# A change to a kernel

A Trainium2 kernel in raw Bass. Each change is traced through the code before it is run; then its result is given, and at the end why.

## The inputs

From the reference program:

~~~python
kernel_name = 'mk_seq_preln_d2_jaxref_r8_b31a83'
~~~

The reference program's inputs, by name, type and shape:

~~~text
L0_attn_x: float32 [16, 256, 128]
L0_attn_Wqkv: float32 [128, 384]
L0_attn_bqkv: float32 [384]
L0_attn_Wout: float32 [128, 128]
L0_attn_bout: float32 [128]
L0_ffn_wf: float32 [128, 128]
L0_ffn_uf: float32 [128, 128]
L0_ffn_bf: float32 [128]
L0_ffn_wi: float32 [128, 128]
L0_ffn_ui: float32 [128, 128]
L0_ffn_bi: float32 [128]
L0_ffn_wc: float32 [128, 128]
L0_ffn_uc: float32 [128, 128]
L0_ffn_bc: float32 [128]
L0_ffn_wo: float32 [128, 128]
L0_ffn_uo: float32 [128, 128]
L0_ffn_bo: float32 [128]
L0_ffn_in_c: float32 [128]
L1_attn_w_qkv: float32 [384, 128]
L1_attn_w_out: float32 [128, 128]
L1_ffn_Wr: float32 [128, 16]
L1_ffn_br: float32 [16]
L1_ffn_W1: float32 [16, 128, 256]
L1_ffn_b1: float32 [16, 256]
L1_ffn_W2: float32 [16, 256, 128]
L1_ffn_b2: float32 [16, 128]
~~~

## The kernel

This version passes the check below. Parts that the changes do not touch are left out, as marked.

~~~python
from contextlib import ExitStack
import concourse.bass as bass
from concourse import mybir
F32 = mybir.dt.float32
BF16 = mybir.dt.bfloat16
I32 = mybir.dt.int32
U32 = mybir.dt.uint32
ALU = mybir.AluOpType
ACT = mybir.ActivationFunctionType
AX = mybir.AxisListType
P = 128
B = 16
S = 256
D = 128
H = 16
HD = D // H
TT = S // P
EPS = 1e-5
NG = 4
SIDES = 2
SLOT = 16
WEIGHED_IN = {3: (0, 1), 5: (2, 3), 7: (4, 5)}
RING = 3
PARTS = 3
HALF = 2
ROWS = 64
MAX_ROW = ROWS - PARTS
# ... lines 28 to 33 stand in the diff
IDLE_AT_END = 10
IDLE_IN_FILL = {-1: 14}
TWO_ONES = 1.0 + 0x3F80 / 2 ** 23
class Signal:
    def __init__(self, nc, ctx, name, per=1):
        self.sem = ctx.enter_context(nc.semaphore(name))
        self.per = per
    def at(self, b, part=None):
        value = b * self.per + (self.per if part is None else part)
        assert not isinstance(value, int) or value > 0
        return value
    def due(self, b, part=None):
        value = b * self.per + (self.per if part is None else part)
        return not isinstance(value, int) or value > 0
def steady(eng, t):
    eng.nop(nofuse=True)
def both_tokens(X, b):
# ... lines 51 to 113 left out
def attention_and_recurrence(nc, ctx, t, out_dbg=None):
    def sb(name, shape, dt=F32):
        return ctx.enter_context(nc.sbuf_tensor(name, shape, dt))
    def sig(name, per=1):
        return Signal(nc, ctx, name, per)
    with ExitStack() as scope:
# ... lines 120 to 123 left out
        X, XN2T, state, carry = t["X"], t["XN2T"], t["state"], t["carry"]
# ... lines 125 to 129 left out
        gates_w, gates_u, gates_uh = tmp("gates_w", [P, 3, D]), tmp("gates_u", [P, 3, D]), tmp("gates_uh", [P, 3, D])
        gates_b, gates_bh = tmp("gates_b", [P, 3]), tmp("gates_bh", [P, 3])
# ... lines 132 to 140 left out
        QS = [tmp(f"QS_{r}", [P, H // HALF, S], BF16) for r in range(RING)]
        KS = [tmp(f"KS_{r}", [P, H // HALF, S], BF16) for r in range(RING)]
        V = [tmp(f"V_{r}", [P, TT, H, 32]) for r in range(RING)]
        negmax = [tmp(f"negmax_{r}", [P, TT, HALF, H // HALF]) for r in range(RING)]
# ... lines 145 to 147 left out
        probs = [tmp(f"probs_{r}", [P, HALF, 2, S]) for r in range(4)]
        OT = [tmp(f"OT_{r}", [P, SIDES, S]) for r in range(RING)]
# ... lines 150 to 154 left out
        xn2T = tmp("xn2T", [P, S])
        gate = tmp("gate", [P, 2, S])
        carried = tmp("carried", [P, 2, S])
        p_exp = psum("p_exp", 1024)
        p_small = psum("p_small", 1024)
        p_tok, p_cell = p_small[:, 0:512], p_small[:, 512:1024]
        p_max = psum("p_max", 1024)
        p_out = psum("p_out")
        p_misc = psum("p_misc")
        scratch = [nc.dram_tensor(f"scratch_{r}", [2, PRODUCTS, HD, H * S], BF16).ap() for r in range(RING)]
# ... lines 165 to 171 left out
        fill_set = [sig(f"stack_set{r}", 2) for r in range(RING)]
        stats_a, root_a, norm_a = sig("stats_a"), sig("root_a", ROOT_STEPS), sig("norm_a", 2)
        xnT_p, xnT_s = sig("xnT_p"), sig("xnT_s")
        qk_p, qk_s = sig("qk_p"), sig("qk_s", 2)
        v_p, v_s = sig("v_p"), sig("v_s")
        split = sig("split", 4)
        parts_out = sig("parts_out", 16 * 6)
        stack_in = sig("stack_in", 16 * 2 * HALF)
        max_p, max_s = sig("max_p", UNITS), sig("max_s", UNITS)
        msplit = sig("msplit", 4)
        maxT_p, maxT_s = sig("maxT_p"), sig("maxT_s")
        maxrow_out, maxrow_in = sig("maxrow_out", 16), sig("maxrow_in", 16 * HALF)
        score_p, prob_s, pv_p = sig("score_p", 8), sig("prob_s", 8), sig("pv_p", 8)
        OT_s = sig("OT_s", SIDES)
        xb_s = sig("xb_s")
        OQ_p, rz_s, on_s = sig("OQ_p"), sig("rz_s"), sig("on_s")
        onT_p, onT_s = sig("onT_p"), sig("onT_s")
# ... lines 189 to 195 stand in the diff
        LAST = B + 5
        PEEL = 6
        def pipeline(eng, iteration):
            rounds = (B - 2 - PEEL) // RING
            for n in range(-2, PEEL):
                iteration(n, n % RING)
            with eng.Fori(0, rounds, 1) as k:
                for c in range(RING):
                    iteration(k * RING + (PEEL + c), (PEEL + c) % RING)
            for n in range(PEEL + rounds * RING, LAST):
                iteration(n, n % RING)
        def active(n, lag):
            return not isinstance(n, int) or 0 <= n - lag < B
        def at(n, first):
            return isinstance(n, int) and n == first
        def load_bias(eng, dims):
            for d in dims:
                eng.dma_start(bqk[d * H:(d + 1) * H, :], t["bqk"].rearrange("(h v d) j -> d v h j", v=HALF, d=HD)[d]).then_inc(qk_w_in.sem, 16)
# ... lines 214 to 216 left out
        last_gates = [p_misc, p_max, p_out]
        block = scope.enter_context(nc.Block())
        @block.sync
        def _(sp):
# ... lines 221 to 227 left out
            def iteration(n, r):
# ... lines 229 to 231 left out
                def write_parts(b, q, step, pieces):
                    sp.wait_ge(split.sem, split.at(b, step))
                    to = scratch[q].rearrange("j s d (h t) -> j (d h) s t", t=S)
                    for side, i, lo, hi in pieces:
                        source = part[:, 1, i:i + hi - lo, :] if side else part[:, 0, i:i + 1, :].broadcast_to([P, hi - lo, S])
                        sp.dma_start(to[side][:, lo:hi, :], source).then_inc(parts_out.sem, 16)
# ... lines 238 to 242 left out
                if active(n, 1):
                    sp.wait_ge(maxT_s.sem, maxT_s.at(n - 1))
# ... lines 245 to 248 left out
                if active(n, 1):
# ... lines 250 to 252 left out
                    for u in range(HALF):
                        row = u * ROWS + MAX_ROW
                        sp.dma_start(QS[q][row:row + PARTS, :, :], max_rows[:, u * H // HALF:(u + 1) * H // HALF, :]).then_inc(maxrow_in.sem, 16)
                if active(n, -1):
# ... lines 257 to 262 left out
                    for side, stack in ((1, KS[q]), (0, QS[q])):
                        rows = scratch[q][side].rearrange("s d c -> (s d) c")
                        for u in range(HALF):
                            sp.dma_start(stack[u * ROWS:u * ROWS + PRODUCTS * HD, :, :], rows[:, u * H // HALF * S:(u + 1) * H // HALF * S])\
                                .then_inc(stack_in.sem, 16)
                if at(n, 1):
                    sp.dma_start(X[:, 20:2 * B, :].rearrange("p (b i) d -> p b (i d)", i=TT), xv[:, 10:B, :]).then_inc(x_in[0].sem, 16)
                    sp.dma_start(gates_w[:, :, :], t["gates_w"]).then_inc(w_in.sem, 16)
# ... lines 271 to 276 left out
        def _(pool):
            identity(pool, t)
            def setup():
                pool.memset(zeros[:, :], 0.0).then_inc(setup_done.sem, 1)
                pool.wait_ge(w_in.sem, w_in.at(0))
                pool.tensor_scalar(gates_uh[:, :, :], gates_u[:, :, :], 0.5, None, ALU.mult).then_inc(setup_done.sem, 1)
                pool.tensor_scalar(gates_bh[:, :], gates_b[:, :], 0.5, None, ALU.mult).then_inc(setup_done.sem, 1)
                pool.wait_ge(setup_done.sem, 3)
                pool.tensor_scalar(state[:, :], zeros[:, :], c_start[:, 0:1], 2.0, ALU.add, ALU.mult)\
# ... lines 286 to 293 left out
            def split_max(b, q):
                pool.wait_ge(max_s.sem, max_s.at(b))
# ... lines 296 to 298 left out
                full = negmax[q][:, :, :, :].rearrange("p i v h -> p i (v h)")
# ... lines 300 to 308 left out
            def iteration(n, r):
# ... lines 310 to 325 left out
                if active(n, 4):
                    b = n - 4
                    pool.wait_ge(xn2T_s.sem, xn2T_s.at(b))
                    steady(pool, t)
                    pool.tensor_copy(XN2T[:, b, :], xn2T[:, :]).then_inc(xn2T_k.sem, 1)
# ... lines 331 to 345 left out
                if active(n, 2):
                    b, q = n - 2, (r - 2) % RING
                    if x1_s.due(b - RING):
                        pool.wait_ge(x1_s.sem, x1_s.at(b - RING))
                    steady(pool, t)
                    pool.tensor_tensor(xb[q][:, :, :], X[:, bass.ds(2 * b, 2), :],
                                       bo[:, :].rearrange("p (o d) -> p o d", o=1).broadcast_to([P, TT, D]), ALU.add)\
                        .then_inc(xb_s.sem, 1)
                if active(n, 3):
                    b, q = n - 3, r
                    pool.wait_ge(stats_b.sem, stats_b.at(b))
                    if at(b, B - 1):
                        root_begun(t, pool, mv2[q][:, :, 2], root2[q], root_b, b)
                    else:
                        inverse_root(t, pool, mv2[q][:, :, 2], root2[q], root_b, b)
                        if xn2T_p.due(b - RING):
                            pool.wait_ge(xn2T_p.sem, xn2T_p.at(b - RING))
                        layer_norm(b, mv2[q], root2[q], xn2[q], root_b, norm_b)
            pipeline(pool, iteration)
        @block.vector
        def _(dve):
            def layer_stats(b, mv, st, prev_norm):
                if prev_norm.due(b - RING):
# ... lines 369 to 381 stand in the diff
                dve.tensor_copy(part[:, :, 0, :], qk[0][:, :, :]).then_inc(split.sem, 1)
                dve.wait_ge(split.sem, split.at(0, 1))
                dve.tensor_tensor(rest[:, :, :], qk[0][:, :, :], part[:, :, 0, :], ALU.subtract).then_inc(split.sem, 1)
                dve.wait_ge(split.sem, split.at(0, 2))
                dve.tensor_copy(part[:, :, 1, :], rest[:, :, :]).then_inc(split.sem, 1)
                dve.wait_ge(split.sem, split.at(0, 3))
                dve.tensor_tensor(part[:, :, 2, :], rest[:, :, :], part[:, :, 1, :], ALU.subtract).then_inc(split.sem, 1)
            def step_cell(b):
                dve.wait_ge(gc_s.sem, gc_s.at(b))
                if at(b, 0):
                    dve.wait_ge(setup_done.sem, 4)
                dve.wait_ge(gfi_s.sem, gfi_s.at(b))
                dve.scalar_tensor_tensor(out=carried[:, :, :], in0=gate[:, :, :], scalar=1.0, in1=carry[:, :, :], op0=ALU.add, op1=ALU.mult)\
                    .then_inc(cell.sem, 1)
                dve.wait_ge(cell.sem, cell.at(b, 1))
                dve.scalar_tensor_tensor(out=state[:, :], in0=carried[:, 0, :], scalar=0.5, in1=carried[:, 1, :], op0=ALU.mult, op1=ALU.add)\
                    .then_inc(cell.sem, 1)
            def quotient(b):
                dve.wait_ge(OQ_p.sem, OQ_p.at(b))
                if onT_p.due(b - 1):
                    dve.wait_ge(onT_p.sem, onT_p.at(b - 1))
                heads = p_tok.rearrange("p (i h c) -> p i h c", i=TT, c=SLOT)
                dve.reciprocal(rz[:, :, :], heads[:, :, :, HD]).then_inc(rz_s.sem, 1)
                dve.wait_ge(rz_s.sem, rz_s.at(b))
                dve.tensor_tensor(on[:, :, :].rearrange("p i (h d) -> p i h d", d=HD), heads[:, :, :, 0:HD],
                                  rz[:, :, :].rearrange("p i (h o) -> p i h o", o=1).broadcast_to([P, TT, H, HD]), ALU.mult)\
                    .then_inc(on_s.sem, 1)
            def iteration(n, r):
                for i in range(4):
                    if at(n, (-2, -1, 0, 2)[i]):
                        dve.wait_ge(x_in[i].sem, 16)
                if at(n, PEEL - 1):
                    dve.wait_ge(x_in[0].sem, 32)
# ... lines 415 to 426 stand in the diff
                        if isinstance(n, int) and n < RING:
                            dve.wait_ge(t["v_set"].sem, 2 * n + 2)
                        if at(n, 0):
                            dve.wait_ge(bv_in.sem, bv_in.at(0))
                        dve.tensor_tensor(V[r][:, :, :, SLOT:SLOT + HD], p_tok[:, 0:S].rearrange("p (i h d) -> p i h d", i=TT, d=HD),
                                          bv[:, :].rearrange("p (o h d) -> p o h d", o=1, d=HD).broadcast_to([P, TT, H, HD]), ALU.add)\
                            .then_inc(v_s.sem, 1)
                    if s == 4 and active(n, -2):
                        q = (r + 2) % RING
                        layer_stats(n + 2, mv1[q], stats_a, norm_a)
                        if at(n, -2):
                            dve.memset(QS[0][:, :, :].bitcast(F32), 0.0).then_inc(fill_set[0].sem, 1)
                            normalized_by_vector(dve, X, mv1[0], root1[0], xn1[0], root_a, norm_a, 0)
                        if at(n, -1):
                            first_split()
                    for q in range(RING):
                        if s == 5 and at(n, (-2, -1, -1)[q]):
                            if q:
                                dve.memset(QS[q][:, :, :].bitcast(F32), 0.0).then_inc(fill_set[q].sem, 1)
                            dve.memset(KS[q][:, :, :].bitcast(F32), TWO_ONES).then_inc(fill_set[q].sem, 1)
                            dve.memset(V[q][:, :, :, :], 0.0).then_inc(t["v_set"].sem, 1)
                            dve.wait_ge(t["v_set"].sem, 2 * q + 1)
                            dve.memset(V[q][:, :, :, SLOT + HD:SLOT + HD + 1], 1.0).then_inc(t["v_set"].sem, 1)
                    if s == 6 and active(n, 3):
                        b = n - 3
                        dve.wait_ge(proj_p.sem, proj_p.at(b))
# ... lines 453 to 459 stand in the diff
                        if at(b, B - 1):
                            dve.wait_ge(xn2T_p.sem, xn2T_p.at(b - RING))
                            normalized_by_vector(dve, X, mv2[r], root2[r], xn2[r], root_b, norm_b, b)
            pipeline(dve, iteration)
        @block.scalar
        def _(act):
            act.dma_start(Wqkv[:, :], t["Wqkv"]).then_inc(wqkv_in.sem, 16)
            load_bias(act, range(HD // 2))
            act.wait_ge(wqkv_in.sem, wqkv_in.at(0))
            for j in range(2):
                act.activation(Wqk[:, j, :].rearrange("p (d v h) -> p d v h", v=HALF, h=H // HALF),
                               Wqkv[:, j * D:(j + 1) * D].rearrange("p (h v d) -> p d v h", v=HALF, d=HD), ACT.Copy).then_inc(turned.sem, 1)
            def later_loads():
                act.dma_start(bo[:, :], t["bout"].partition_broadcast(P)).then_inc(w_in.sem, 16)
                act.dma_start(Wout[:, :], t["Wout"]).then_inc(w_in.sem, 16)
            def iteration(n, r):
                for s in range(8):
                    if active(n, 2):
                        b = n - 2
                        act.wait_ge(score_p.sem, score_p.at(b, s + 1))
                        if pv_p.due(b, s - 3):
# ... lines 481 to 487 stand in the diff
                            act.wait_ge(v_p.sem, v_p.at(b - RING))
# ... lines 489 to 494 stand in the diff
                        if split.due(b - RING):
                            act.wait_ge(split.sem, split.at(b - RING))
                        if at(b, 0):
                            act.wait_ge(qk_w_in.sem, qk_w_in.at(0))
                            act.wait_ge(bias_set.sem, 1)
                        for j, sc in enumerate((SCALE, 1.0)):
                            act.activation(qk[q][:, j, :], p_misc[:, j * S:(j + 1) * S], ACT.Identity,
                                           bias=(bqk_s if j == 0 else bqk)[:, j:j + 1], scale=sc).then_inc(qk_s.sem, 1)
                        if at(n, 0):
                            later_loads()
                        if at(n, 1):
                            act.dma_start(X[:, 8:20, :].rearrange("p (b i) d -> p b (i d)", i=TT), t["x_dram"].rearrange("(b p i) d -> p b (i d)", p=P, i=TT)[:, 4:10, :]).then_inc(x_in[3].sem, 16)
                    if s == 3 and active(n, 4):
                        b = n - 4
                        act.wait_ge(xn2T_p.sem, xn2T_p.at(b))
                        if gfi_p.due(b - 1):
                            act.wait_ge(xn2T_k.sem, xn2T_k.at(b - 1))
                            last = gfi_p if active(n, 3) else gc_p
                            act.wait_ge(last.sem, last.at(b - 1))
                        act.activation(xn2T[:, :], p_cell[:, 0:S], ACT.Copy).then_inc(xn2T_s.sem, 1)
                    if s == 4 and active(n, 3):
                        b = n - 3
                        act.wait_ge(onT_p.sem, onT_p.at(b))
                        if active(n, 1):
                            act.wait_ge(maxT_p.sem, maxT_p.at(n - 1))
                        if proj_p.due(b - 1):
                            act.wait_ge(proj_p.sem, proj_p.at(b - 1))
                        act.activation(onT[:, :], (p_misc if active(n, 2) else p_exp)[:, 0:S], ACT.Copy).then_inc(onT_s.sem, 1)
                    if s == 4 and active(n, 1):
                        b = n - 1
                        act.wait_ge(maxT_p.sem, maxT_p.at(b))
                        if maxrow_in.due(b - 1):
                            act.wait_ge(maxrow_in.sem, maxrow_in.at(b - 1))
                        act.activation(maxT[:, :], p_misc[0:PARTS * H, S:S + S // 2].bitcast(BF16), ACT.Copy).then_inc(maxT_s.sem, 1)
                    if s == 5 and active(n, 2):
                        copy_out(n - 2, (r - 2) % RING, 0)
                    if s == (5 if active(n, 2) else 7) and active(n, 4):
                        b = n - 4
                        act.wait_ge(gc_p.sem, gc_p.at(b))
# ... lines 534 to 550 stand in the diff
                    if OQ_p.due(b - RING):
                        act.wait_ge(OQ_p.sem, OQ_p.at(b - RING))
                act.activation(OT[q][:, side, :], p_out[:, 0:S], ACT.Copy).then_inc(OT_s.sem, 1)
            pipeline(act, iteration)
        @block.tensor
        def _(pe):
            def scores(b, q, s):
                g, kt = s // 2, s % 2
                if prob_s.due(b, s):
                    pe.wait_ge(prob_s.sem, prob_s.at(b, s))
                for w in range(2):
                    for v in range(HALF):
                        rows, h = slice(v * ROWS, (v + 1) * ROWS), 2 * g + w
                        mm = pe.matmul(p_exp[:, (2 * v + w) * S:(2 * v + w + 1) * S], KS[q][rows, h, kt * P:(kt + 1) * P], QS[q][rows, h, :],
                                       start=True, stop=True)
                mm.then_inc(score_p.sem, 1)
            def weigh(b, q, s):
                g, kt = s // 2, s % 2
                pe.wait_ge(prob_s.sem, prob_s.at(b, s + 1))
                if s == 0:
                    pe.wait_ge(v_s.sem, v_s.at(b))
                side, lane = g // 2, g % 2
                if s % 4 == 0:
                    if OT_s.due(b, side):
                        pe.wait_ge(OT_s.sem, OT_s.at(b, side))
                values = V[q][:, kt, :, :].rearrange("p h c -> p (h c)")
                for j in range(4):
                    first = (4 * g + j) * 32 + (1 - lane) * SLOT
# ... lines 579 to 600 stand in the diff
                    pe.wait_ge(qk_s.sem, qk_s.at(n))
                pe.wait_ge(norm_a.sem, norm_a.at(c))
                turn(p_misc, xn1[qc]).then_inc(xnT_p.sem, 1)
# ... lines 604 to 626 stand in the diff
                        first = i * S + side * P
                        turned_heads = p_tok[:, first:first + P].rearrange("p (l j c) -> p j l c", l=2, j=4)
                        mm = pe.transpose(turned_heads, OT[r][:, side, i * P:(i + 1) * P], ident[:, :])
# ... lines 630 to 638 stand in the diff
                    pe.wait_ge(qk_s.sem, qk_s.at(n + 1))
                elif not active(n, 2):
                    pe.wait_ge(prob_s.sem, prob_s.at(B - 1))
                else:
                    pe.wait_ge(gfi_s.sem, gfi_s.at(n - 5))
                pe.wait_ge(on_s.sem, on_s.at(n - 3))
                turn(p_misc if active(n, 2) else p_exp, on).then_inc(onT_p.sem, 1)
            def turn_max(n):
                if not active(n, 3):
                    pe.wait_ge(qk_s.sem, qk_s.at(n + 1))
                if at(n, 1):
                    pe.wait_ge(consts.sem, t["n_consts"])
                pe.wait_ge(msplit.sem, msplit.at(n - 1))
                steady(pe, t)
                for i in range(TT):
                    mm = pe.transpose(p_misc[0:PARTS * H, S + i * P // 2:S + (i + 1) * P // 2].bitcast(BF16),
# ... lines 655 to 660 stand in the diff
                for i in range(TT):
                    mm = pe.matmul(p_tok[:, i * P:(i + 1) * P], onT[:, i * P:(i + 1) * P], Wout[:, :], start=True, stop=True)
                mm.then_inc(proj_p.sem, 1)
            def candidate(n, bank):
                b = n - 4
                if cell.due(b - 1):
                    pe.wait_ge(cell.sem, cell.at(b - 1))
                else:
                    pe.wait_ge(setup_done.sem, 4)
                if active(n, 2):
                    pe.wait_ge(xn2T_s.sem, xn2T_s.at(b))
                else:
# ... lines 673 to 691 stand in the diff
                for j in range(3):
                    pe.matmul(last_gates[j][:, 0:S], gates_w[:, j, :], xn2T[:, :], start=True, stop=False)
                pe.wait_ge(cell.sem, cell.at(b - 1))
                for j in range(3):
                    pe.matmul(last_gates[j][:, 0:S], gates_uh[:, j, :], state[:, :], start=False, stop=True).then_inc((gc_p if j == 2 else gfi_p).sem, 1)
                for _ in range(IDLE_AT_END):
# ... lines 698 to 715 stand in the diff
                        turn_max(n)
                    if active(n, 2) and active(n, 4):
                        candidate(n, p_cell)
                    if active(n, 3) and not active(n, 2):
                        project_out(n, r)
                elif s == 6:
# ... lines 722 to 732 stand in the diff
            def iteration(n, r):
                if at(n, -1):
                    pe.wait_ge(consts.sem, 1)
                for _ in range(IDLE_IN_FILL.get(n, 0) if isinstance(n, int) else 0):
                    pe.matmul(p_exp[:, 0:P], ident[:, :], ident[:, :], start=True, stop=True)
                for s in range(8):
                    if active(n, 2):
                        if s == 0:
                            pe.wait_ge(maxrow_in.sem, maxrow_in.at(n - 2))
# ... lines 742 to 749 stand in the diff
                        if u == 0:
# ... lines 751 to 757 stand in the diff
                    for u in WEIGHED_IN.get(s, ()) if active(n, 2) else ():
                        weigh(n - 2, (r - 2) % RING, u)
                    if s % 2 == 0:
                        whole_array(n, r, s)
            pipeline(pe, iteration)
E = 16
HID = 256
TOP = 2
TOKENS = B * S
REGION = TOKENS + P
TILES = 80
MOST_TILES = (TOP * TOKENS + E * (P - 1)) // P
ROW = D + 2
NOWHERE = 4 * TOKENS
PAIR = 2
STORED = 3
Z2 = 3 * D
# ... lines 775 to 786 left out
def linear_attention_and_routing(nc, ctx, t):
    def sig(name, per=1):
        return Signal(nc, ctx, name, per)
    with ExitStack() as scope:
# ... lines 791 to 794 left out
        X, XN2T, state, ident = t["X"], t["XN2T"], t["state"], t["ident"]
# ... lines 796 to 854 left out
        def active(n, lag):
            return not isinstance(n, int) or 0 <= n - lag < B
        def at(n, first):
            return isinstance(n, int) and n == first
# ... lines 859 to 981 left out
        def _(dve):
            def root_step(m, step):
# ... lines 984 to 989 left out
                else:
# ... lines 991 to 993 left out
                    elif step == 2:
# ... lines 995 to 1159 left out
        def _(act):
            def iteration(n, r):
                if active(n, 6):
# ... lines 1163 to 1167 left out
                    for i in range(TT):
                        act.activation(pay[b % STORED][:, :, i, 0:D], X[:, bass.ds(2 * b + i, 1), :].broadcast_to([P, TOP, D]), ACT.Identity,
                                       bias=root[b + 3][:, 2, TT + i:TT + i + 1], scale=root[b + 3][:, 0, TT + i:TT + i + 1]).then_inc(nm4.sem, 1)
                if active(n, 1):
# ... lines 1172 to 1175 left out
                    act.activation(hT[b % PAIR][:, :], p_h[:, 0:S], ACT.Tanh, bias=w["bo"][:, 0:1]).then_inc(h_s.sem, 1)
# ... lines 1177 to 1198 left out
                if active(n, 2):
# ... lines 1200 to 1204 left out
                    for i in range(TT):
                        act.activation(xn3[b % PAIR][:, i, :], X[:, 2 * b + i, :], ACT.Identity, bias=root[b][:, 2, i:i + 1],
                                       scale=root[b][:, 0, i:i + 1]).then_inc(nm3.sem, 1)
                if active(n, 6):
# ... lines 1209 to 1212 left out
                    for i in range(TT):
                        act.activation(odds[:, 1, i:i + 1], best[:, i, 0:1], ACT.Exp, bias=best[:, i, 1:2], scale=-1.0).then_inc(odds_s.sem, 1)
# ... lines 1215 to 1238 left out
        def _(pe):
            if t["cell"].due(B - 1):
                pe.wait_ge(t["cell"].sem, t["cell"].at(B - 1))
            pe.wait_ge(w["loaded"].sem, w["loaded"].at(0))
            def turn(dst, src):
                for i in range(TT):
                    mm = pe.transpose(dst[:, i * P:(i + 1) * P], src[:, i, 0:P], ident[:, :])
                return mm
            def iteration(n, r):
                if active(n, 5):
# ... lines 1249 to 1252 left out
                    for i in range(TT):
                        mm = pe.matmul(p_u[:, i * P:(i + 1) * P], on3T[:, i * P:(i + 1) * P], w["Wout2"][:, :], start=True, stop=True)
                    mm.then_inc(u_p.sem, 1)
# ... lines 1256 to 1281 left out
                if active(n, 4):
# ... lines 1283 to 1287 left out
                    for i in range(TT):
                        mm = pe.matmul(p_kvo[:, 0:D + H], feat[b % PAIR][:, i, D:2 * D], KVones[b % PAIR][:, i, :], start=(i == 0), stop=(i == 1))
                    mm.then_inc(kv_p.sem, 1)
# ... lines 1291 to 1301 left out
                if active(n, 6):
# ... lines 1303 to 1306 left out
                    for i in range(TT):
                        mm = pe.matmul(p_r[:, i * E:(i + 1) * E], xn4T[:, i * P:(i + 1) * P], w["Wr"][:, :], start=True, stop=True)
                    mm.then_inc(lg_p.sem, 1)
                if active(n, 4):
# ... lines 1311 to 1313 left out
                    for i in range(TT):
                        mm = pe.matmul(p_kvo[:, i * S:i * S + D + H], qfT[:, i * P:(i + 1) * P], KVm[:, :], start=True, stop=True)
                    mm.then_inc(o_p.sem, 1)
                if active(n, 0):
# ... lines 1318 to 1323 left out
                    pe.matmul(p_h[:, 0:S], uoh[:, :], state[:, :], start=False, stop=True).then_inc(z_p.sem, 1)
                if active(n, 4):
# ... lines 1326 to 1329 left out
                    elif onT3_s.due(b - 1):
                        pe.wait_ge(onT3_s.sem, onT3_s.at(b - 1))
                    turn(p_tb, on3).then_inc(onT3_p.sem, 1)
                if active(n, 2):
# ... lines 1334 to 1337 left out
                    elif x3T_s.due(b - 1):
# ... lines 1339 to 1353 left out
def experts(nc, ctx, scope, t, banks, before):
    def sig(name, per=1):
        return Signal(nc, ctx, name, per)
# ... lines 1357 to 1363 left out
    rows = [tmp(f"rows{r}", [P, 2, ROW]) for r in range(R3)]
# ... lines 1365 to 1407 left out
    def expert_pool(pool):
        def step(i, k, r):
            if i is None:
                return
            for h in range(tiles_of(i)):
# ... lines 1413 to 1415 left out
                pool.indirect_dma_start(out=back, out_offset=bass.IndirectOffsetOnAxis(ap=rows[r][:, h, D + 1:ROW].bitcast(U32), axis=0), in_=y[r][:, h, :],
                                        in_offset=None, bounds_check=TOP * TOKENS - 1, oob_is_err=False).then_inc(yout[r].sem, 16)
        pipeline(pool, step)
    def expert_sp(sp):
        sp.wait_ge(table.sem, 1)
        def step(i, k, r):
# ... lines 1422 to 1433 left out
            for h in range(tiles_of(i)):
                at = nc.s_assert_within((word >> PLACE_BITS * h) & ((1 << PLACE_BITS) - 1), 0, E * STRIDE,
                                        skip_runtime_bounds_check_because="plan_tiles clamps every place to E * STRIDE") * P
                sp.dma_start(rows[r][:, h, :], disp[bass.ds(at, P), :]).then_inc(rows_first.sem if isinstance(i, int) and i + h == 0 else rows_in[r].sem, 16)
# ... lines 1438 to 1448 left out
    def expert_dve(dve):
# ... lines 1450 to 1455 left out
        def step(i, k, r):
            if i is not None:
# ... lines 1458 to 1460 left out
                for h in range(tiles_of(i)):
                    theirs = w["expert"][:, bass.ds(es[h], 1), :].rearrange("p o c -> p (o c)").bitcast(I32)
                    done = dve.tensor_scalar(own[r][:, h, :].bitcast(I32), theirs, every_bit[:, 0:1], None, ALU.bitwise_and)
                done.then_inc(w_s.sem, 2)
            for j, q, _ in behind(i, k, r, 3):
                for h in range(2) if parted(j) else ():
                    dve.wait_ge(y_p.sem, y_p.at(j, h + 1))
                    dve.tensor_scalar(y[q][:, h, :], p_y[2 * j + h][:, 0:D], rows[q][:, h, D:D + 1], None, ALU.mult).then_inc(y_s.sem, 1)
            for j, q, kq in behind(i, k, r, 4):
# ... lines 1470 to 1475 left out
                dve.tensor_tensor(y[q][:, 0:n, :], p_y[q % 4][:, 0:n * D].rearrange("p (h d) -> p h d", h=n),
                                  rows[q][:, 0:n, D:D + 1].broadcast_to([P, n, D]), ALU.mult).then_inc(y_s.sem, 2)
# ... lines 1478 to 1495 left out
    def expert_act(act):
# ... lines 1497 to 1499 left out
        def gelued(j, q, h):
# ... lines 1501 to 1503 left out
            for c in range(2):
                done = act.activation(hid[q][:, h, c, :], p_hid[h][:, c * P:(c + 1) * P], ACT.Gelu, bias=own[q][:, h, HID + c:HID + c + 1])
            done.then_inc(hid_s.sem, 1)
# ... lines 1507 to 1512 left out
        def hidden(i, k, r):
            for j, q, _ in behind(i, k, r, 1):
# ... lines 1515 to 1518 left out
                for h in range(tiles_of(j)):
                    for c in range(2):
                        done = act.activation(hid[q][:, h, c, :], p_hid[q % 2][:, (2 * h + c) * P:(2 * h + c + 1) * P], ACT.Gelu,
                                              bias=own[q][:, h, HID + c:HID + c + 1])
                done.then_inc(hid_s.sem, 2)
        def step(i, k, r):
# ... lines 1525 to 1533 left out
            elif isinstance(i, int) and i == PARTED:
# ... lines 1535 to 1540 left out
    def expert_pe(pe):
# ... lines 1542 to 1546 left out
        def turn_of(r, h, dst):
            return pe.transpose(dst, rows[r][:, h, 0:D], ident[:, :])
        def hidden_of(q, h, c, dst):
            return pe.matmul(dst, own[q][:, h, c * P:(c + 1) * P], xT[q][:, h * P:(h + 1) * P], start=True, stop=True)
        def outputs_of(q, h, dst):
            pe.matmul(dst, w["ones16"][:, :], own_b2[q][:, h, :], start=True, stop=False)
            for c in range(2):
                first = HID + 2 + c * D
                mm = pe.matmul(dst, hid[q][:, h, c, :], own[q][:, h, first:first + D], start=False, stop=(c == 1))
            return mm
        def turn_first(i, h):
            if i + h == 0:
                pe.wait_ge(rows_first.sem, rows_first.at(0))
            elif h == 0 or i == 0:
# ... lines 1561 to 1564 left out
        def hidden_first(j, h):
# ... lines 1566 to 1570 left out
            for c in range(2):
                mm = hidden_of(j, h, c, p_hid[h][:, c * P:(c + 1) * P])
            mm.then_inc(hid_p.sem, 1)
# ... lines 1574 to 1576 left out
        def turn(i, k, r):
            if i is not None:
                pe.wait_ge(rows_in[r].sem, rows_in[r].at(k, 16 * (tiles_of(i) if r else 1)))
                pe.wait_ge(x_s.sem, banks_of(x_s, i))
                for h in range(tiles_of(i)):
                    mm = turn_of(r, h, p_x[r % 2][:, h * P:(h + 1) * P])
                mm.then_inc(x_p.sem, 2)
        def hidden(i, k, r):
            for j, q, _ in behind(i, k, r, 1):
# ... lines 1586 to 1588 left out
                for h in range(tiles_of(j)):
                    for c in range(2):
                        mm = hidden_of(q, h, c, p_hid[q % 2][:, (2 * h + c) * P:(2 * h + c + 1) * P])
                mm.then_inc(hid_p.sem, 2)
        def outputs(i, k, r):
            for j, q, _ in behind(i, k, r, 2):
                pe.wait_ge(y_s.sem, y_s.at(1, j - 1) if isinstance(j, int) and j < 2 * PARTED else y_s.at(j - 4, 2) if not isinstance(j, int) or j > 5 else y_s.at(1))
                pe.wait_ge(hid_s.sem, hid_s.at(j))
                for h in range(tiles_of(j)):
                    mm = outputs_of(q, h, p_y[q % 4][:, h * D:(h + 1) * D])
                mm.then_inc(y_p.sem, 2)
        def first(i, k, r):
# ... lines 1601 to 1611 left out
            elif i == 2:
                turn(i, k, r)
                outputs_first(1, 0)
            elif i == 3:
# ... lines 1616 to 1618 left out
            elif i == 4:
# ... lines 1620 to 1631 left out
def program(nc, x, Wqkv, bqk, bv, Wout, bout, gates_w, gates_u, gates_b, in_c, wo, uo, bo, Wqkv2, Wout2, Wr, br, W1, W2, b2, cosf, sinf, out):
    with ExitStack() as ctx:
        def sb(name, shape, dt=F32):
            return ctx.enter_context(nc.sbuf_tensor(name, shape, dt))
        t = dict(x_dram=x, Wqkv=Wqkv, bqk=bqk, bv=bv, Wout=Wout, bout=bout, gates_w=gates_w, gates_u=gates_u, gates_b=gates_b,
                 in_c=in_c, out=out)
        t["X"], t["XN2T"], t["state"] = sb("X", [P, 2 * B, D]), sb("XN2T", [P, B, S]), sb("carry", [P, 2, S])
        t["carry"] = carry = t["state"]
        t["state"] = carry[:, 0, :]
# ... lines 1641 to 1647 left out
                           before=sb("before", [P, P], BF16), ones16=sb("ones16", [P, P], BF16), iota_e=sb("iota_e", [P, E]),
# ... lines 1649 to 1660 left out
        w.update(expert=sb("expert", [P, E, EXPERT_ROW]), b_all=sb("b_all", [E, D]),
                 fill=sb("fill", [P, BLANK, ROW]))
# ... lines 1663 to 1666 left out
def kernel(**inputs):
# ... lines 1668 to 1679 left out
    laid = {
# ... lines 1681 to 1683 left out
        "gates_w": np.stack([ffn("wf").T, ffn("wi").T, ffn("wc").T], 1),
# ... lines 1685 to 1705 left out
~~~

## The check

Each version is built for the chip and then run in the instruction-level simulator with its race detector on. The run must end, and the outputs must be finite and agree with the reference within bounds. A version can fail by a data race, a semaphore race, a deadlock, NaN or inf, wrong values, a read of memory that it has not written, or a refusal by the build. The simulator fills memory that was never written with NaN and refuses most reads of bytes that still belong to an earlier tile. The race detector takes semaphore waits and drains, with what follows from them, as order. Queue order serves between TensorE's matmuls and transposes, except in the row-tile case below; on another engine it does not order a compute instruction's write after an earlier compute instruction's read, whatever the distance. It also counts as data races, when nothing orders them, two engines on one PSUM bank and 32-partition quadrant, reads included; two matmuls from different row tiles of one tiling mode into one bank and quadrant; and two Pool instructions in which different Q7 cores both read or both write the same 16 partitions, the cores being counted from each operand's start partition. A wait on an engine's compute instruction covers its earlier compute instructions. Most reads of SBUF or PSUM bytes last written under another tensor's name are refused, padding included.

## Change 1, to the kernel above

~~~diff
--- before.py
+++ after.py
@@ -28,6 +28,8 @@
 PRODUCTS = 6
 SCALE = HD ** -0.5
 UNITS = 8
+IN_SMALL = 1
+CELL = 1
 AHEAD = 5
 ROOT_STEPS = 6
 IDLE_FOR_LAST = 5
@@ -189,7 +191,7 @@
         proj_p, x1_s = sig("proj_p"), sig("x1_s")
         stats_b, root_b, norm_b = sig("stats_b"), sig("root_b", ROOT_STEPS), sig("norm_b", 2)
         xn2T_p, xn2T_s, xn2T_k = sig("xn2T_p"), sig("xn2T_s"), sig("xn2T_k")
-        gfi_p, gfi_s = sig("gfi_p"), sig("gfi_s", 2)
+        gfi_p, gfi_s = sig("gfi_p", 2), sig("gfi_s", 2)
         gc_p, gc_s = sig("gc_p"), sig("gc_s")
         cell = sig("cell", 2)
         t["cell"] = cell
@@ -369,13 +371,13 @@
                     dve.wait_ge(prev_norm.sem, prev_norm.at(b - RING))
                 steady(dve, t)
                 dve.bn_stats(mv[:, :, :], both_tokens(X, b)).then_inc(st.sem, 1)
-            def row_max(b, q, u):
+            def row_max(b, q, u, bank):
                 i, hp = u // 4, u % 4
                 dve.wait_ge(max_p.sem, max_p.at(b, u + 1))
                 if u == 0:
                     if msplit.due(b - RING):
                         dve.wait_ge(msplit.sem, msplit.at(b - RING))
-                dve.tensor_reduce(negmax[q][:, i, :, 2 * hp:2 * hp + 2], p_max[:, :].rearrange("p (v w k) -> p v w k", v=HALF, k=S),
+                dve.tensor_reduce(negmax[q][:, i, :, 2 * hp:2 * hp + 2], bank[:, :].rearrange("p (v w k) -> p v w k", v=HALF, k=S),
                                   AX.X, ALU.max, negate=True).then_inc(max_s.sem, 1)
             def first_split():
                 dve.wait_ge(qk_s.sem, qk_s.at(0))
@@ -415,12 +417,12 @@
                 for s in range(8):
                     b, q, u, on_now = unit_of(n, r, s)
                     if on_now:
-                        row_max(b, q, u)
-                    if s == 0 and active(n, 5):
+                        row_max(b, q, u, p_small if s == IN_SMALL else p_max)
+                    if s == (CELL if active(n, 2) else 0) and active(n, 5):
                         step_cell(n - 5)
                     if s == 2 and active(n, 3):
                         quotient(n - 3)
-                    if s == 1 and active(n, 0):
+                    if s == 4 and active(n, 0):
                         dve.wait_ge(v_p.sem, v_p.at(n))
                         if pv_p.due(n - RING):
                             dve.wait_ge(pv_p.sem, pv_p.at(n - RING))
@@ -453,7 +455,7 @@
                         dve.wait_ge(xb_s.sem, xb_s.at(b))
                         dve.tensor_tensor(X[:, bass.ds(2 * b, 2), :], p_tok[:, 0:S].rearrange("p (i d) -> p i d", i=TT), xb[r][:, :, :], ALU.add)\
                             .then_inc(x1_s.sem, 1)
-                    if s == 7 and active(n, 3):
+                    if s == 6 and active(n, 3):
                         b = n - 3
                         dve.wait_ge(x1_s.sem, x1_s.at(b))
                         layer_stats(b, mv2[r], stats_b, norm_b)
@@ -481,7 +483,7 @@
                             act.wait_ge(pv_p.sem, pv_p.at(b, s - 3))
                         act.activation(probs[s % 4][:, :, :, :].rearrange("p v w q -> p (v w q)"), p_exp[:, :], ACT.Exp)\
                             .then_inc(prob_s.sem, 1)
-                    if s == 0 and active(n, -1):
+                    if s == 1 and active(n, -1):
                         b, q = n + 1, (r + 1) % RING
                         act.wait_ge(xnT_p.sem, xnT_p.at(b))
                         if v_p.due(b - RING):
@@ -489,6 +491,8 @@
                         act.activation(xn1T[q][:, :], p_misc[:, 0:S], ACT.Copy).then_inc(xnT_s.sem, 1)
                     if s == 1 and active(n, 3):
                         copy_out(n - 3, r, 1)
+                    if s == 1 and active(n, 5) and active(n, 3):
+                        half_gate(n - 5, 1)
                     if s == 2 and active(n, -1):
                         b, q = n + 1, (r + 1) % RING
                         act.wait_ge(qk_p.sem, qk_p.at(b))
@@ -534,17 +538,16 @@
                         if cell.due(b - 1):
                             act.wait_ge(cell.sem, cell.at(b - 1))
                         act.activation(carry[:, 1, :], (p_cell if active(n, 2) else p_out)[:, 0:S], ACT.Tanh, bias=gates_b[:, 2:3]).then_inc(gc_s.sem, 1)
-                    if s == (7 if active(n, 2) else 5) and active(n, 4):
-                        b = n - 4
-                        act.wait_ge(gfi_p.sem, gfi_p.at(b))
-                        if cell.due(b - 1):
-                            act.wait_ge(cell.sem, cell.at(b - 1))
-                        for j in range(2):
-                            if at(b, B - 1) and j:
-                                act.wait_ge(gfi_p.sem, gfi_p.at(b) + 1)
-                            source = last_gates[j][:, 0:S] if at(b, B - 1) else p_misc[:, j * S:(j + 1) * S]
-                            act.activation(gate[:, j, :], source, ACT.Tanh, bias=gates_bh[:, j:j + 1], scale=0.5)\
-                                .then_inc(gfi_s.sem, 1)
+                    if s == (6 if active(n, 2) else 5) and active(n, 4):
+                        half_gate(n - 4, 0)
+                    if s == 5 and active(n, 4) and not active(n, 2):
+                        half_gate(n - 4, 1)
+            def half_gate(b, j):
+                act.wait_ge(gfi_p.sem, gfi_p.at(b, 2 if at(b, B - 2) and j == 0 else j + 1))
+                if cell.due(b - 1):
+                    act.wait_ge(cell.sem, cell.at(b - 1))
+                source = last_gates[j][:, 0:S] if at(b, B - 1) else p_misc[:, j * S:(j + 1) * S]
+                act.activation(gate[:, j, :], source, ACT.Tanh, bias=gates_bh[:, j:j + 1], scale=0.5).then_inc(gfi_s.sem, 1)
             def copy_out(b, q, side):
                 act.wait_ge(pv_p.sem, pv_p.at(b, 4 * side + 4))
                 if side == 0:
@@ -579,22 +582,34 @@
                     mm = pe.matmul(p_out[32 * j:32 * j + 32, 0:S], values[:, first:first + 32], probs[s % 4][:, j % HALF, j // HALF, :],
                                    start=(s % 4 == 0), stop=(s % 4 == 3))
                 mm.then_inc(pv_p.sem, 1)
-            def maxima(b, q, u):
+            def maxima(b, q, u, bank):
                 i, hp = u // 4, u % 4
                 for w in range(2):
                     for v in range(HALF):
                         rows, h = slice(v * ROWS, v * ROWS + MAX_ROW), 2 * hp + w
-                        mm = pe.matmul(p_max[:, (2 * v + w) * S:(2 * v + w + 1) * S], QS[q][rows, h, i * P:(i + 1) * P], KS[q][rows, h, :],
+                        mm = pe.matmul(bank[:, (2 * v + w) * S:(2 * v + w + 1) * S], QS[q][rows, h, i * P:(i + 1) * P], KS[q][rows, h, :],
                                        start=True, stop=True)
                 mm.then_inc(max_p.sem, 1)
             def turn(dst, src):
                 for i in range(TT):
                     mm = pe.transpose(dst[:, i * P:(i + 1) * P], src[:, i, :], ident[:, :])
                 return mm
+            def bank_free(n, s, b, u):
+                if s == IN_SMALL:
+                    if active(n, 4):
+                        pe.wait_ge(x1_s.sem, x1_s.at(n - 4))
+                    else:
+                        pe.wait_ge(v_s.sem, v_s.at(n - 1))
+                    if active(n, 5):
+                        pe.wait_ge(gc_s.sem, gc_s.at(n - 5))
+                else:
+                    done = u - 1 if s == IN_SMALL + 1 else u
+                    if max_s.due(b, done):
+                        pe.wait_ge(max_s.sem, max_s.at(b, done))
             def turn_xn1(n, r):
                 c, qc = n + 1, (r + 1) % RING
                 if active(n, 5):
-                    pe.wait_ge(gfi_s.sem, gfi_s.at(n - 5))
+                    pe.wait_ge(gfi_s.sem, gfi_s.at(n - 5, 1))
                 elif active(n, 2):
                     pe.wait_ge(maxT_s.sem, maxT_s.at(n - 2))
                 elif active(n, 0):
@@ -604,23 +619,27 @@
             def project_qk(n, r):
                 c, qc = n + 1, (r + 1) % RING
                 pe.wait_ge(xnT_s.sem, xnT_s.at(c))
+                if active(n, 5):
+                    pe.wait_ge(gfi_s.sem, gfi_s.at(n - 5))
                 if at(c, 0):
                     pe.wait_ge(turned.sem, turned.at(0))
                 for j in range(2):
                     mm = pe.matmul(p_misc[:, j * S:(j + 1) * S], Wqk[:, j, :], xn1T[qc][:, :], start=True, stop=True)
                 mm.then_inc(qk_p.sem, 1)
             def project_v(n, r):
-                if active(n, 4):
-                    pe.wait_ge(x1_s.sem, x1_s.at(n - 4))
+                if active(n, 3):
+                    pe.wait_ge(on_s.sem, on_s.at(n - 3))
+                elif active(n, 1):
+                    pe.wait_ge(max_s.sem, max_s.at(n - 1, 7))
                 for i in range(TT):
                     mm = pe.matmul(p_tok[:, i * P:(i + 1) * P], xn1T[r][:, i * P:(i + 1) * P], Wqkv[:, 2 * D:3 * D], start=True, stop=True)
                 mm.then_inc(v_p.sem, 1)
             def turn_heads(n, r):
                 b = n - 3
                 pe.wait_ge(OT_s.sem, OT_s.at(b))
-                if active(n, 0):
-                    pe.wait_ge(v_s.sem, v_s.at(n))
-                elif active(n, 4):
+                if active(n, 1):
+                    pe.wait_ge(max_s.sem, max_s.at(n - 1, 7))
+                else:
                     pe.wait_ge(x1_s.sem, x1_s.at(n - 4))
                 for i in range(TT):
                     for side in range(SIDES):
@@ -630,9 +649,9 @@
                 mm.then_inc(OQ_p.sem, 1)
             def turn_xn2(n, r):
                 b = n - 4
-                pe.wait_ge(norm_b.sem, norm_b.at(b))
                 if gc_s.due(b - 1):
                     pe.wait_ge(gc_s.sem, gc_s.at(b - 1))
+                pe.wait_ge(norm_b.sem, norm_b.at(b))
                 turn(p_cell, xn2[(r - 4) % RING]).then_inc(xn2T_p.sem, 1)
             def turn_on(n, r):
                 if active(n, -1):
@@ -655,6 +674,8 @@
                                       maxpart[:, i, :, :].rearrange("p k h -> p (k h)"), ident16[:, :])
                 mm.then_inc(maxT_p.sem, 1)
             def project_out(n, r):
+                if active(n, 0):
+                    pe.wait_ge(v_s.sem, v_s.at(n))
                 pe.wait_ge(onT_s.sem, onT_s.at(n - 3))
                 if at(n, 3):
                     pe.wait_ge(w_in.sem, w_in.at(0))
@@ -673,19 +694,24 @@
                     pe.wait_ge(OT_s.sem, OT_s.at(B - 1))
                 pe.matmul(bank[:, 0:S], gates_w[:, 2, :], xn2T[:, :], start=True, stop=False)
                 pe.matmul(bank[:, 0:S], gates_uh[:, 2, :], state[:, :], start=False, stop=True).then_inc(gc_p.sem, 1)
+            def forget(n):
+                if active(n, 1):
+                    pe.wait_ge(maxT_s.sem, maxT_s.at(n - 1))
+                else:
+                    pe.wait_ge(onT_s.sem, onT_s.at(n - 3))
+                pe.matmul(p_misc[:, 0:S], gates_w[:, 0, :], xn2T[:, :], start=True, stop=False)
+                pe.matmul(p_misc[:, 0:S], gates_uh[:, 0, :], state[:, :], start=False, stop=True).then_inc(gfi_p.sem, 1)
+            def admit(n):
+                pe.wait_ge(gfi_s.sem, gfi_s.at(n - 5, 1))
+                pe.matmul(p_misc[:, S:2 * S], gates_w[:, 1, :], xn2T[:, :], start=True, stop=False)
+                pe.matmul(p_misc[:, S:2 * S], gates_uh[:, 1, :], state[:, :], start=False, stop=True).then_inc(gfi_p.sem, 1)
             def two_gates(n):
                 b = n - 4
-                if active(n, 1):
-                    pe.wait_ge(maxT_s.sem, maxT_s.at(n - 1))
-                elif active(n, 2):
-                    pe.wait_ge(onT_s.sem, onT_s.at(n - 3))
-                else:
-                    pe.wait_ge(xn2T_s.sem, xn2T_s.at(b))
-                    pe.wait_ge(cell.sem, cell.at(b - 1))
+                pe.wait_ge(xn2T_s.sem, xn2T_s.at(b))
+                pe.wait_ge(cell.sem, cell.at(b - 1))
                 for j in range(2):
                     pe.matmul(p_misc[:, j * S:(j + 1) * S], gates_w[:, j, :], xn2T[:, :], start=True, stop=False)
-                    mm = pe.matmul(p_misc[:, j * S:(j + 1) * S], gates_uh[:, j, :], state[:, :], start=False, stop=True)
-                mm.then_inc(gfi_p.sem, 1)
+                    pe.matmul(p_misc[:, j * S:(j + 1) * S], gates_uh[:, j, :], state[:, :], start=False, stop=True).then_inc(gfi_p.sem, 1)
             def gates_of_last(b):
                 pe.wait_ge(xn2T_s.sem, xn2T_s.at(b))
                 pe.wait_ge(gc_s.sem, gc_s.at(b - 1))
@@ -698,18 +724,20 @@
                     pe.matmul(p_exp[:, 512:512 + P], ident[:, :], ident[:, :], start=True, stop=True)
             def whole_array(n, r, s):
                 if s == 0:
+                    if active(n, 5) and active(n, 3):
+                        admit(n)
                     if active(n, -1):
                         turn_xn1(n, r)
-                    if active(n, 0):
-                        project_v(n, r)
                 elif s == 2:
+                    if active(n, 3):
+                        turn_heads(n, r)
                     if active(n, -1):
                         project_qk(n, r)
-                    if active(n, 3):
-                        turn_heads(n, r)
                     if active(n, 4):
                         turn_xn2(n, r)
                 elif s == 4:
+                    if active(n, 0):
+                        project_v(n, r)
                     if active(n, 3):
                         turn_on(n, r)
                     if active(n, 1):
@@ -722,11 +750,12 @@
                     if at(n - 4, B - 1):
                         gates_of_last(n - 4)
                         return
+                    if active(n, 4) and active(n, 2):
+                        forget(n)
                     if active(n, 3) and active(n, 2):
                         project_out(n, r)
-                    if active(n, 4):
+                    if active(n, 4) and not active(n, 2):
                         two_gates(n)
-                    if active(n, 4) and not active(n, 2):
                         candidate(n, p_out)
                         for _ in range(IDLE_FOR_LAST):
                             pe.matmul(p_exp[:, 512:512 + P], ident[:, :], ident[:, :], start=True, stop=True)
@@ -742,8 +771,7 @@
                         scores(n - 2, (r - 2) % RING, s)
                     b, q, u, on_now = unit_of(n, r, s)
                     if on_now:
-                        if max_s.due(b, u):
-                            pe.wait_ge(max_s.sem, max_s.at(b, u))
+                        bank_free(n, s, b, u)
                         if at(b, 0) and u == 0:
                             for _ in range(IDLE_IN_FILL[-1]):
                                 pe.matmul(p_exp[:, 0:P], ident[:, :], ident[:, :], start=True, stop=True)
@@ -751,7 +779,7 @@
                             pe.wait_ge(stack_in.sem, stack_in.at(b))
                             if isinstance(n, int) and n < RING:
                                 pe.wait_ge(fill_set[q].sem, fill_set[q].at(0))
-                        maxima(b, q, u)
+                        maxima(b, q, u, p_small if s == IN_SMALL else p_max)
                     if s == 1 and active(n, 3):
                         weigh(n - 3, r, 6)
                         weigh(n - 3, r, 7)
~~~

### Trace

1. Hunks in order.
- Constants `IN_SMALL = 1`, `CELL = 1`.
- `gfi_p` now counts 2 per batch.
- `row_max` and `maxima` take a bank: step 1 uses `p_small` (p_tok and p_cell), other steps `p_max`.
- DVE: `step_cell` goes to step 1, the V addition to step 4, `layer_stats` of the second norm to step 6.
- ACT: the `xn1T` copy goes to step 1; gates are read by `half_gate`, j=0 at step 6, j=1 at step 1 of the next iteration.
- PE: new `bank_free`, `forget`, `admit`; changed waits in `turn_xn1`, `project_qk`, `project_v`, `turn_heads`, `project_out`, `two_gates`; new order in `whole_array`.

2. Unit mapping. `unit_of` is left out. With `AHEAD = 5`, the waits `max_s.at(n-1, 7)` and `v_s.at(n-1)` fit steps 0, 1, 2 running units 5, 6, 7 of batch n-1, and step 3 starting unit 0 of batch n. The rest uses that reading. The opposite reading (step 1 = unit 4) would make `turn_heads` at step 2 wait for a unit issued later, but it does not fit `split_max` and `turn_max(n)` finishing batch n-1 by step 4 with AHEAD 5. The line itself is unseen.

3. p_max reuse. Step 2, unit 7: `done = u - 1` = 6, so unit 5 (step 0, the last p_max user) has been read. Step 3, unit 0: `max_s.at(b, 0)` = 8b, all of the batch before. Step 0, unit 5 waits for 5. Unit 6 lies in p_small, so skipping it at step 2 loses nothing.

4. Is p_small free at step 1? The p_tok half: n=1..3 waits `v_s.at(n - 1)`, the V addition of step 4 in n-1. At n=4 and later the last user is `project_out` of n-1 for batch n-4, and its reader signals `x1_s.at(n - 4)`. The p_cell half: n=4 has no earlier `turn_xn2`; from n=5, `gc_s.at(n - 5)` covers the candidate of n-1. The last such unit is n=16 (`x1_s(12)`, `gc_s(11)`). Those readers followed complete matmuls, so row tiles against whole-array writes are ordered too. Within `maxima`, v=0 fills columns 0..511 and v=1 fills 512..1023, so the two row tiles use different banks.

5. Who overwrites p_small next? n=1,2: `project_v` waits `max_s.at(n - 1, 7)`. n=3..16: `turn_heads` at step 2 waits the same, and `turn_xn2` into p_cell follows it on the PE. n=17, 18: `x1_s.at(n - 4)`, for batches 13, 14, the adds of the previous iteration. Each is issued after unit 6 was issued at step 1, and DVE reads unit 6 before `step_cell`, so the wait can be met.

6. p_tok afterwards. `turn_heads` (step 2), `quotient` reads, `project_v` (step 4) waits `on_s.at(n - 3)`, V addition reads, `project_out` waits `v_s.at(n)`. At n=16, 17 there is no V; `turn_on` has already waited `on_s`. At n=18, `project_out` at step 4 also follows `turn_on`. Each writer has its reader behind it.

7. p_misc, middle trip n=8. `forget(7)` wrote columns 0:256 for batch 3 after `maxT_s.at(6)`; ACT copies onT before maxT, so that wait covers both. `half_gate(3, 0)` waits gfi_p ≥ 7 and makes gfi_s 7. At n=8 `admit` waits `gfi_s.at(3, 1)` = 7, writes 256:512, gfi_p = 8. `turn_xn1` then writes 0:256 in the same bank. Can ACT read the bank meanwhile? ACT at step 1 first copies xn1T behind `xnT_p.at(9)`, which covers the transposes; `half_gate(3, 1)` comes after it in the code. The next PE write, `project_qk`, waits `xnT_s` and the full `gfi_s.at(n - 5)` = 8. No overlap remains.

8. Accumulation bits. The Trainium skill's PSUM page says a first matmul clears bits over the whole bank. `forget` finishes its group before `admit` starts, and each gate's start/stop pair is adjacent, except in `gates_of_last`, where the three gates are in separate banks. The columns 0:S have been read before `admit`. No open group loses its bits.

9. Operands of the late `admit`. xn2T is overwritten at ACT step 3 only after `gfi_p.at(b - 1)`, now value 2b, including `admit` of this iteration. State is overwritten by `step_cell(n - 5)` only after `gfi_s.at(n - 5)`, hence after `half_gate(…, 1)`. State for `forget(n)` is new enough because `candidate` at step 4 waited `cell.at(b - 1)`; it also waited `xn2T_s` or `setup_done` as needed.

10. Tail. n=15..17: no `turn_xn1`; `turn_on` waits `gfi_s.at(n - 5)` full. n=17: `forget` takes the `onT_s.at(14)` branch. n=18: `admit` for batch 13, `half_gate(13, 1)` at step 1, `step_cell(13)` at DVE step 0 waits for it; ACT needs only `weigh` of PE step 1, so no cycle. `two_gates` for batch 14 waits `cell.at(13)`, and `half_gate(14, 0)` waits gfi_p = 30, both halves, so ACT is not on the bank during the second pair. n=19: p_misc, p_max and p_out are separate banks; j=0 waits 31, j=1 waits 32. `gc_s.at(14)` covers the earlier gate reads, since gc is issued later on ACT.

11. First trips. `gfi_p.due(-1)` is -2+2 = 0, so no wait. `turn_xn1` at n=3, 4 waits `maxT_s.at(n - 2)`; at n=5 `gfi_s` ≥ 1. In the loop (n=6..11) every `at` is false, and `half_gate` waits j+1, as intended. `half_gate` is defined beside `copy_out`, before `pipeline(act, iteration)` runs.

12. Cycle check across engines. PE step 1 needs signals of n-1; ACT step 1 needs `admit`, `turn_xn1`, scores and `weigh`; DVE step 1 needs ACT step 1; PE step 2 needs DVE unit 6 (before `step_cell`) and `OT_s`. DVE step 4 waits for `project_v`, which precedes `turn_on` and `turn_max`, so `stats_a` and msplit cannot close a loop through it. DVE step 6 puts the x1 addition ahead of `layer_stats`, which waits `x1_s`. V overwritten at step 4 still waits `pv_p.at(n - 3)`; xn1T[r] is protected by `v_p.at(b - RING)`.

13. Weighing. No fault was reached. The riskiest access is ACT's `half_gate(n - 5, 1)` read of p_misc beside `turn_xn1`; the preceding `act.wait_ge(xnT_p.sem, xnT_p.at(b))` and the `gfi_s.at(n - 5)` wait in `project_qk` close it. The residual risk is the unseen `unit_of` and Pool lines. The forecast is a pass.

Verdict before the run: it passes the check (chance of passing: 86 in 100).

### Result

The version passed the check.

## Why change 1 passed

A near version failed with a data race:

~~~text
PsumBankConflict: PSUM bank conflict (core 0): Activation READ(p_misc) and the earlier PE WRITE(p_misc) both use PSUM bank 7, partitions 0-31, and nothing orders them: the earlier instruction is PE instruction #1938 and engine Activation is only synchronized with PE instructions through #1936.
Prior Instruction I-5633 :  PE Matmult out=[dt.float32@p_misc_set+256:[[512, 128], [1, 256]]] in=[dt.float32@carry_set:[[512, 128], [1, 256]], dt.float32@gates_uh_set+128:[[384, 128], [1, 128]]] start_tensor_calc=False stop_tensor_calc=True tile_size=(128, 128) tile_position=(0, 0)  update:S[gfi_p]++1
[cut]
~~~

From that version to this one:

~~~diff
--- before.py
+++ after.py
@@ -544,5 +544,5 @@
                         half_gate(n - 4, 1)
             def half_gate(b, j):
-                act.wait_ge(gfi_p.sem, gfi_p.at(b, j + 1))
+                act.wait_ge(gfi_p.sem, gfi_p.at(b, 2 if at(b, B - 2) and j == 0 else j + 1))
                 if cell.due(b - 1):
                     act.wait_ge(cell.sem, cell.at(b - 1))
~~~

The easiest place to break is n = 18, batch `B - 2` = 14. There `two_gates` fills both halves of `p_misc` back to back, and each half raises `gfi_p`: to 29 after j = 0, to 30 after j = 1. Both halves share one bank. `half_gate(14, 0)` now waits for 30 through `2 if at(b, B - 2) and j == 0 else j + 1`, so ACT reads after all four matmuls.

The near version waited for `j + 1`, here 29. Its message names PE write #1938 at `p_misc_set+256` with `gates_uh_set+128`, the second matmul of j = 1, while Activation is synchronized through #1936. That fits the release by j = 0's last matmul; the batch is likely 14, as the message does not print it.

Other batches need no such wait. In the steady run `admit` waits `gfi_s.at(n - 5, 1)`, so the j = 1 matmuls start after the j = 0 read. For batch 15, `last_gates` puts the gates in separate PSUM tensors.

The deciding rule is the stated check, repeated by the message: two engines on one bank and quadrant must be ordered, disjoint columns included. The Trainium skill's PSUM page reports the same collision on trn2. A chip run of either version: not run.

The trace in hindsight. The forecast was right. Step 10 decided it: "`half_gate(14, 0)` waits gfi_p = 30, both halves" recounts as 14 * 2 + 2 = 30, and it gives the bank as the reason. Step 7 closes the steady run, recounted for batch 3: `gfi_p` 7 then 8, `gfi_s` 7 before `admit`.

Step 12's cycle check is thin: PE step 1 also needs `prob_s` from ACT step 0 of the same iteration. Step 13 ranked the j = 1 read as riskiest, whereas the near version broke at a j = 0 read.

Step 2 rested on the left-out `unit_of`; steps 3 to 5 used that mapping. The pass settles the simulator's verdict on those waits, but does not itself print the mapping.

To carry over. When one completion signal is split into one per half of a PSUM bank, check every place that fills both halves without a wait between them, peeled iterations included: the reader of the first half must wait for the last write to the bank.
